# A change to a kernel

A Trainium2 kernel in raw Bass. Each change is traced through the code before it is run; then its result is given, and at the end why.

## The inputs

From the reference program:

~~~python
kernel_name = 'mk_perceiver_d1_seqx_r8_c2f74a'
~~~

The reference program's inputs, by name, type and shape:

~~~text
x: float32 [2, 32, 512]
ctx_4096: float32 [2, 512, 512]
fside_Bx32xSxS2_0: float32 [2, 32, 32, 512]
mask_BxSxS2_bk0: bool [2, 32, 512]
L0_xattn_Wq: float32 [512, 4096]
L0_xattn_Wk: float32 [512, 4096]
L0_xattn_Wv: float32 [512, 4096]
L0_xattn_Wo: float32 [4096, 512]
L0_attn_wq: float32 [512, 512]
L0_attn_bq: float32 [512]
L0_attn_wk: float32 [512, 512]
L0_attn_bk: float32 [512]
L0_attn_wv: float32 [512, 512]
L0_attn_bv: float32 [512]
L0_attn_wl: float32 [512, 512]
L0_attn_bl: float32 [512]
L0_ffn_w_gate: float32 [1376, 512]
L0_ffn_w_up: float32 [1376, 512]
L0_ffn_w_down: float32 [512, 1376]
~~~

## The kernel

This version passes the check below. Parts that the changes do not touch are left out, as marked.

~~~python
import concourse.bass as bass
from concourse import mybir
from contextlib import ExitStack
FP32 = mybir.dt.float32
BF16 = mybir.dt.bfloat16
INT32 = mybir.dt.int32
UINT8 = mybir.dt.uint8
ALU = mybir.AluOpType
ACT = mybir.ActivationFunctionType
AX = mybir.AxisListType
ABSMAX = bass.bass_isa.ReduceOp.absmax
MAX = bass.bass_isa.ReduceOp.max
P = 128
B, S, D = 2, 32, 512
KEYS = 512
ROWS = B * S
DH = 128
HG = 4
GROUPS = 32 // HG
DC = D // P
# ... lines 21 to 23 left out
INTER = 1376
HI = INTER // 2
IC = -(-HI // P)
ITAIL = HI - (IC - 1) * P
H_CUT = IC // 2 * P
HALF_D = D // 2
EPS = 1e-5
BIG = 1e30
RNE = 1.5 * 2.0 ** 23
QMAX = 127.0
RSQRT_SEED = float(0x5F3759DF - 2 ** 31)
def perceiver_layer(nc, x, wq, wk, wv, wo, ctx, fside, mask, awq, awk, awv, abq, abk, abv,
                    wgate, wup, wdown, wdown_tail, consts, out):
    stack = ExitStack()
    with stack:
        def sb(name, shape, dt=FP32):
            return stack.enter_context(nc.sbuf_tensor(name, shape, dt))
        def ps(name, shape, dt=FP32):
            return stack.enter_context(nc.psum_tensor(name, shape, dt))
        def sem(name):
            return stack.enter_context(nc.semaphore(name))
        def sems(name, n=2):
            return [sem(f"{name}{i}") for i in range(n)]
        W4 = HG * D
        wq_sb = [sb(f"wq_sb{s}", [P, W4]) for s in range(2)]
        wk_sb = [sb(f"wk_sb{s}", [P, W4]) for s in range(2)]
        wv_sb = [sb(f"wv_sb{s}", [P, W4]) for s in range(2)]
        wo_sb = [sb(f"wo_sb{s}", [P, W4]) for s in range(2)]
# ... lines 52 to 56 left out
        ident, fold, to_v, to_tok, swap = (const_sb[:, i, :] for i in range(5))
# ... lines 58 to 67 left out
        pv = sb("pv", [P, DC, HG, ROWS])
        pvf = pv[:, :, :, :].rearrange("p c h r -> p (c h r)")
        x_sb = pvf[:, 0:D]
        xn = pvf[:, D:2 * D]
# ... lines 72 to 77 left out
        bias_bc = [wo_sb[0][:, i * D:(i + 1) * D] for i in range(3)]
        stage = [sb(f"stage{s}", [P, 2 * IC * HALF_D]) for s in range(2)]
        mask_u8 = stage[1][:, 0:B * KEYS // 4].bitcast(UINT8).rearrange("p (b k) -> p b k", b=B)
        CW = -(-HI // 32) * 32
        chan_max = [sb(f"chan_max{s}", [P, CW]) for s in range(2)]
        chan_all = [sb(f"chan_all{s}", [P, CW]) for s in range(2)]
        chan_inv = sb("chan_inv", [P, CW // 32])
        gate_q = sb("gate_q", [P, DC, INTER], BF16)
        up_q = sb("up_q", [P, DC, INTER], BF16)
        down_q = sb("down_q", [P, 2, IC, D], BF16)
        gate_s = sb("gate_s", [P, HI])
        up_s = sb("up_s", [P, HI])
        down_s = sb("down_s", [P, HALF_D])
        q_scale = sb("q_scale", [P, 1])
        h_scale = sb("h_scale", [P, 1])
# ... lines 93 to 97 left out
        ps_s = ps("ps_s", [P, B, KEYS])
        ps_k = ps("ps_k", [P, 2, D])
        ps_v = ps("ps_v", [P, B, D])
        ps_qo = ps("ps_qo", [P, D])
        ps_out = ps("ps_out", [P, D])
        x_in, const_in, mask_in, ctx_in = (sem(n) for n in ("x_in", "const_in", "mask_in", "ctx_in"))
        ctx_low_in, side_low_in = sem("ctx_low_in"), sem("side_low_in")
        ctxT_ready, ctxT_copied = sems("ctxT_ready"), sems("ctxT_copied")
        wq_in, wk_in, wv_in, wo_in, fside_in = (sems(n) for n in ("wq_in", "wk_in", "wv_in", "wo_in", "fside_in"))
        bias_in = sem("bias_in")
        stage_in = sems("stage_in")
        out_written = sem("out_written")
        xT_ready, q_nat_ready, q_T_ready = sem("xT_ready"), sem("q_nat_ready"), sem("q_T_ready")
        k_nat_ready, k_T_ready, scores_ready, p_T_ready, pv_ready = (
            sems(n) for n in ("k_nat_ready", "k_T_ready", "scores_ready", "p_T_ready", "pv_ready"))
        o_nat_ready, o_T_ready, out_added = sem("o_nat_ready"), sem("o_T_ready"), sem("out_added")
        q_nat_copied, q_T_copied = sem("q_nat_copied"), sem("q_T_copied")
        k_nat_copied, k_T_copied, p_T_copied, pv_copied = (
            sems(n) for n in ("k_nat_copied", "k_T_copied", "p_T_copied", "pv_copied"))
        o_nat_copied = sem("o_nat_copied")
        qo_emptied = sem("qo_emptied")
        maskadd_ready, side_ready = sem("maskadd_ready"), sem("side_ready")
        biased, max_ready, exp_done, inv_ready, scale_ready, probs_ready = (
            sems(n) for n in ("biased", "max_ready", "exp_done", "inv_ready", "scale_ready", "probs_ready"))
        live_ready, live_reduced, live_flag = sem("live_ready"), sem("live_reduced"), sem("live_flag")
        chan_max_ready, chan_all_ready, piece_done, tail_zeroed = (
# ... lines 124 to 130 stand in the diff
        ctx_flat = ctx_sb[:, :, :, :].rearrange("p b c d -> p (b c d)")
        ctxT_flat = ctxT_sb[:, :, :, :].rearrange("p b c d -> p (b c d)")
        w_half = k_nat[:, :, :].rearrange("p j d -> p (j d)")[:, 0:D]
        x1 = k_nat[:, :, :].rearrange("p j d -> p (j d)")[:, D:2 * D]
        xn2 = k_T[:, :, :, :].rearrange("p b c r -> p (b c r)")[:, 0:D]
        hT = k_T[:, :, :, :].rearrange("p b c r -> p (b c r)")[:, D:2 * D].rearrange("p (c m) -> p c m", c=DC)
        hT_v = p_T[0]
        xn2n = prob[1][:, 1, :]
        k_pad = ctx_flat[:, 0:1024].rearrange("p (h e) -> p h e", e=32)
        q_pad = ctx_flat[:, 1024:2048].rearrange("p (h e) -> p h e", e=32)
        k_flip = ctx_flat[:, 2048:3072].rearrange("p (h r) -> p h r", r=32)
        q_flip = ctx_flat[:, 3072:4096].rearrange("p (h r) -> p h r", r=32)
        k_diag = ctxT_flat[:, 0:2048].rearrange("p (i q t) -> p i q t", i=16, q=4)
# ... lines 144 to 148 left out
        e_sb = pvf[:, 512:1024].rearrange("p (n t) -> p n t", t=32)
        e_flip = prob[0][:, 0, :].rearrange("p (n h) -> p n h", h=32)
        ctx_nat = prob[0][:, 1, :].rearrange("p (d h) -> p d h", h=32)
        x2 = prob[1][:, 0, :]
        xn3 = prob[1][:, 1, :]
        head_max = sb("head_max", [P, 16])
        head_inv = sb("head_inv", [P, 16])
# ... lines 156 to 180 stand in the diff
            at = c % (H_CUT // P)
            return v[:, at, :] if c1 is None else v[:, at:at + c1 - c, :]
        def pv_of(b):
            dst = pv[:, :, :, b * S:(b + 1) * S].rearrange("p c h q -> p (c h) q")
            return dst, ps_v[:, b, :].rearrange("p (x q) -> p x q", q=S)
        block = stack.enter_context(nc.Block())
        def low_kept(eng):
            eng.wait_ge(live_flag, 1)
            return eng.value_load(live_int[0:1, 0:1], min_val=0, max_val=1)
        def either(eng, flag, part):
            with eng.If(flag):
                part(0)
            with eng.Else():
                part(LOW)
        def pieces_of(eng, i, part):
            for turn in range(3):
                with eng.If(i == turn):
                    part(2 * turn)
        @block.sync
        def _(sp):
            def group_of(w, g):
                return w[bass.ds(g, 1)].rearrange("o p n -> (o p) n")
            def load(dst, src, arrived):
                sp.dma_start(dst, src).then_inc(arrived, 16)
            def load_next_side(g, slot, k0):
                for b in range(B):
                    sp.wait_ge(p_T_ready[b], g)
                load_side(g + 1, slot, k0)
            def load_front(g, slot, between=lambda: None):
                sp.wait_ge(q_nat_ready, g + 1)
                load(wq_sb[slot][:, :], group_of(wq, g + 2), wq_in[slot])
                between()
                for j in range(2):
                    sp.wait_ge(k_nat_ready[j], g + 1)
                load(wk_sb[slot][:, :], group_of(wk, g + 2), wk_in[slot])
            def load_side(g, slot, k0, k1=KEYS, arrived=None):
                src = group_of(fside, g).rearrange("p (b k) -> p b k", b=B)
                load(prob[slot][:, :, k0:k1], src[:, :, k0:k1], arrived or fside_in[slot])
            def load_back(g, slot):
                sp.wait_ge(o_nat_ready, g)
                load(wv_sb[slot][:, :], group_of(wv, g + 1), wv_in[slot])
                sp.wait_ge(out_added, g)
                load(wo_sb[slot][:, :], group_of(wo, g + 1), wo_in[slot])
            def load_piece(n):
                s = n % 2
# ... lines 226 to 241 stand in the diff
                load(mask_u8[h * S:(h + 1) * S, :, :], mask, mask_in)
            load(wq_sb[0][:, :], group_of(wq, 0), wq_in[0])
            load(ctx_sb[:, :, KC - 1, :], ctx[:, :, KC - 1, :], ctx_in)
            load(wk_sb[0][:, :], group_of(wk, 0), wk_in[0])
            load_side(0, 0, LOW)
            load(wq_sb[1][:, :], group_of(wq, 1), wq_in[1])
            kept = low_kept(sp)
            def loads(k0):
                if k0 < LOW:
                    for b in range(B):
                        load(ctx_sb[:, b, 0:KC - 1, :], ctx[:, b, 0:KC - 1, :], ctx_low_in)
                    load_side(0, 0, 0, LOW, side_low_in)
                load(wk_sb[1][:, :], group_of(wk, 1), wk_in[1])
                load(wv_sb[0][:, :], group_of(wv, 0), wv_in[0])
                load(wo_sb[0][:, :], group_of(wo, 0), wo_in[0])
                load_front(0, 0)
                load_side(1, 1, k0)
                load(wv_sb[1][:, :], group_of(wv, 1), wv_in[1])
                load(wo_sb[1][:, :], group_of(wo, 1), wo_in[1])
                with sp.Fori(0, 2) as i:
                    load_next_side(2 * i + 1, 0, k0)
                    load_front(2 * i + 1, 1)
                    with sp.If(i == 0):
# ... lines 265 to 267 left out
                    def second_piece():
                        with sp.If(i == 0):
                            load_piece(1)
                    load_front(2 * i + 2, 0, second_piece)
                    with sp.If(i == 1):
# ... lines 273 to 280 left out
            either(sp, kept, loads)
            sp.wait_ge(q_nat_ready, GROUPS - 1)
            load(wq_sb[0][:, :], awk, wq_in[0])
            for j in range(2):
                sp.wait_ge(k_nat_ready[j], GROUPS - 1)
            load(wk_sb[0][:, :], awq, wk_in[0])
            load_piece(4)
            sp.wait_ge(o_nat_ready, GROUPS - 1)
            load(wv_sb[0][:, :], awv, wv_in[0])
            sp.wait_ge(out_added, GROUPS - 1)
            for i, a in enumerate((abk, abq, abv)):
                load(bias_bc[i], a.partition_broadcast(P), bias_in)
            load_piece(5)
            sp.wait_ge(T["y_done"], 1)
            for half in range(2):
                sp.dma_start(out[:, half * HALF_D:(half + 1) * HALF_D],
                             y_sb[half * ROWS:(half + 1) * ROWS, :]).then_inc(out_written, 16)
            sp.wait_ge(out_written, 32)
        @block.gpsimd
        def _(pool):
# ... lines 301 to 305 left out
            nc.gpsimd.tensor_scalar(maskadd[:, :, :], mask_u8[:, :, :], -1.0, BIG, ALU.add, ALU.mult).then_inc(maskadd_ready, 1)
            kept = low_kept(pool)
            pool.wait_ge(maskadd_ready, 1)
            def side(g, slot, turn, k0, first=False):
                pool.wait_ge(fside_in[slot], 16 * (turn + 1))
                if first and k0 < LOW:
                    pool.wait_ge(side_low_in, 16)
# ... lines 313 to 330 stand in the diff
                with pool.Fori(0, GROUPS // 2 - 1) as i:
                    with pool.If(i == 2):
                        divide(1)
                    side(2 * i + 2, 0, i + 1, k0)
                    with pool.If(i == 1):
                        channel_max(1)
                    with pool.If(i == 2):
                        channel_max(2)
                    side(2 * i + 3, 1, i + 1, k0)
                    with pool.If(i == 0):
# ... lines 341 to 347 stand in the diff
            nc.gpsimd.memset(ctx_flat[:, 0:2048], 0.0).then_inc(T["pads_zeroed"], 1)
            nc.gpsimd.memset(ctxT_flat[:, 0:3712], 0.0).then_inc(T["pads_zeroed"], 1)
            pool.wait_ge(T["pads_zeroed"], 2)
# ... lines 351 to 362 stand in the diff
        def _(act):
            act.dma_start(const_sb[:, :, :], consts).then_inc(const_in, 16)
            for h in range(2, HG):
                act.dma_start(mask_u8[h * S:(h + 1) * S, :, :], mask).then_inc(mask_in, 16)
            def copy(dst, src):
                return nc.scalar.activation(dst, src, ACT.Copy)
            act.wait_ge(const_in, 16)
            copy(ident_bf[:, :], ident).then_inc(ident_bf_ready, 1)
            act.wait_ge(xT_ready, 1)
            copy(xT[:, :, :], ps_qo[:, 0:DC * ROWS].rearrange("p (c r) -> p c r", c=DC)).then_inc(qo_emptied, 1)
            def copy_context_T(n):
                c = KC - 1 - n
                for b in range(B):
                    act.wait_ge(ctxT_ready[b], n + 1)
                    copy(ctxT_sb[:, b, :, c * P:(c + 1) * P], ps_s[:, b, :].rearrange("p (m k) -> p m k", m=DC))\
                        .then_inc(ctxT_copied[b], 1)
            def exponentials(g, slot, k0):
                for b in range(B):
                    act.wait_ge(max_ready[b], g + 1)
                    p = prob[slot][:, b, k0:KEYS]
                    nc.scalar.activation(p, p, ACT.Exp, bias=row_negmax[:, b:b + 1],
                                         accum_out=row_sum[:, b:b + 1]).then_inc(exp_done[b], 1)
            def copy_q(g):
                act.wait_ge(q_nat_ready, g + 1)
                nc.scalar.activation(q_nat[:, :], ps_qo[:, 0:2 * DH], ACT.Copy, scale=q_scale[:, :]).then_inc(q_nat_copied, 1)
            def copy_q_T(g):
                act.wait_ge(q_T_ready, g + 1)
                copy(q_T[:, :, :].rearrange("p j r -> p (j r)"), ps_qo[:, 0:2 * P]).then_inc(q_T_copied, 1)
            def copy_k(g):
                for j in range(2):
                    act.wait_ge(k_nat_ready[j], g + 1)
                    copy(k_nat[:, j, :], ps_k[:, j, :]).then_inc(k_nat_copied[j], 1)
            def copy_k_T(g):
                for j in range(2):
                    act.wait_ge(k_T_ready[j], g + 1)
                    copy(*k_T_halves(j)).then_inc(k_T_copied[j], 1)
            def step(g, slot, k0, front=True, following=True):
                c0 = k0 // P
                for b in range(B):
                    act.wait_ge(p_T_ready[b], g)
                    copy(p_T[b][:, c0:KC, :].rearrange("p c m -> p (c m)"), ps_s[:, b, k0:KEYS]).then_inc(p_T_copied[b], 1)
                if front:
                    copy_q_T(g)
                for b in range(B):
                    act.wait_ge(pv_ready[b], g)
                    copy(*pv_of(b)).then_inc(pv_copied[b], 1)
# ... lines 409 to 411 left out
                act.wait_ge(o_nat_ready, g)
                copy(o_nat[:, :], ps_qo[:, 0:2 * DH]).then_inc(o_nat_copied, 1)
                act.wait_ge(o_T_ready, g)
                copy(o_T[:, :, :].rearrange("p j r -> p (j r)"), ps_qo[:, 0:2 * P]).then_inc(qo_emptied, 1)
# ... lines 416 to 426 left out
            def main(k0):
                for n in range(1, KC - k0 // P):
                    copy_context_T(n)
                exponentials(0, 0, k0)
                copy_q(1)
                with act.Fori(0, GROUPS // 2 - 1) as i:
                    step(2 * i + 1, 1, k0)
                    step(2 * i + 2, 0, k0)
# ... lines 435 to 451 stand in the diff
            nc.scalar.activation(e_sb, e_sb, ACT.Exp, scale=HD ** -0.5).then_inc(T["head_exp"], 1)
            act.wait_ge(T["v_flipped"], 1)
# ... lines 454 to 459 stand in the diff
                .then_inc(T["xqT_copied"], 1)
            act.wait_ge(T["tok_perm"], 1)
            copy(x2_tok[:, :], ps_out[:, 0:HALF_D]).then_inc(T["x2_tok_copied"], 1)
            for n in range(2):
                at = slice(n * HI // 2, (n + 1) * HI // 2)
                act.wait_ge(T["gate_scaled"], n + 1)
                nc.scalar.activation(sig[:, at], g_act[:, at], ACT.Silu).then_inc(T["sig_ready"], 1)
            act.wait_ge(T["hqT_ready"], 1)
            copy(h_T[:, 0:H_CUT // P, :], hq_ps(0, H_CUT // P)).then_inc(T["hqT_copied"], 1)
        @block.vector
        def _(dve):
            v = nc.vector
            count = [0]
            def link(ins):
                count[0] += 1
                ins.then_inc(dve_step, 1)
                dve.wait_ge(dve_step, count[0])
            def centre(dst, src):
                link(v.bn_stats(ln_stats[:, :], src))
                link(v.bn_aggr(ln_mv[:, :], ln_stats[:, :]))
                return v.tensor_scalar(dst, src, ln_mv[:, 0:1], None, ALU.subtract)
            def inverse_deviation(y):
                a, u, y0 = (ln_y[:, i:i + 1] for i in range(3))
                v1, v2 = ln_v[:, 0:1], ln_v[:, 1:2]
                link(v.tensor_scalar(v1, ln_mv[:, 1:2], EPS, (16.0 / 3.0) ** 2, ALU.add, ALU.mult))
                v.tensor_scalar(v2, ln_mv[:, 1:2], EPS, 4.0, ALU.add, ALU.mult)
                link(v.tensor_scalar(ln_i[:, :], v1.bitcast(INT32), 1, None, ALU.logical_shift_right))
                link(v.tensor_scalar(y0.bitcast(INT32), ln_i[:, :], -1.0, RSQRT_SEED, ALU.mult, ALU.add))
                link(v.scalar_tensor_tensor(out=a, in0=y0, scalar=v1, in1=y0, op0=ALU.mult, op1=ALU.mult))
                link(v.scalar_tensor_tensor(out=u, in0=a, scalar=10.0 / 3.0, in1=a, op0=ALU.subtract, op1=ALU.mult))
# ... lines 490 to 503 stand in the diff
                blocks = CW if n < 4 else HALF_D
                allmax = chan_all[s][:, 0:width]
# ... lines 506 to 513 stand in the diff
                inv = chan_inv[:, 0:blocks // 32, None]
                v.reciprocal(inv, flip.rearrange("p (j k) -> p j k", k=32)[:, :, 0:1]).then_inc(scale_step, 1)
                dve.wait_ge(scale_step, 3 * n + 3)
# ... lines 517 to 537 stand in the diff
                    p = prob[slot][:, b, k0:KEYS]
                    dve.wait_ge(scores_ready[b], g + 1)
                    v.scalar_tensor_tensor(out=p, in0=ps_s[:, b, k0:KEYS], scalar=DH ** -0.5, in1=p,
                                           op0=ALU.mult, op1=ALU.add).then_inc(biased[b], 1)
                    dve.wait_ge(biased[b], g + 1)
                    v.tensor_reduce(row_negmax[:, b:b + 1], p, AX.X, ALU.max, negate=True).then_inc(max_ready[b], 1)
                for b in range(B):
# ... lines 545 to 548 left out
                    v.scalar_tensor_tensor(out=row_scale[:, b:b + 1], in0=row_negmax[:, b:b + 1], scalar=0.1 * BIG,
                                           in1=row_inv[:, b:b + 1], op0=ALU.is_lt, op1=ALU.mult)\
                        .then_inc(scale_ready[b], 1)
                    dve.wait_ge(scale_ready[b], g + 1)
                    v.tensor_scalar(p, p, row_scale[:, b:b + 1], None, ALU.mult).then_inc(probs_ready[b], 1)
            dve.wait_ge(mask_in, 16 * HG)
            v.tensor_reduce(live[:, :], mask_u8[:, :, 0:LOW], AX.XY, ALU.max).then_inc(live_ready, 1)
            dve.wait_ge(x_in, 16 * 2)
            centre(xn, x_sb).then_inc(xn_ready, 1)
            inverse_deviation(q_scale[:, :]).then_inc(q_scale_ready, 1)
            for s in range(2):
                link(v.memset(chan_all[s][:, HI:CW], 1.0))
            kept = low_kept(dve)
            def finish(n):
                piece_scale(n)
                if n % 2 == 0:
                    piece_divide(n)
                    piece_round(n)
            def main(k0):
                softmax(0, 0, k0)
                with dve.Fori(0, GROUPS // 2 - 1) as i:
                    softmax(2 * i + 1, 1, k0)
                    with dve.If(i == 1):
                        finish(0)
                        piece_max(1)
                    with dve.If(i == 2):
                        piece_round(1)
                        piece_max(2)
                    softmax(2 * i + 2, 0, k0)
                    with dve.If(i == 0):
                        piece_max(0)
                    with dve.If(i == 1):
                        piece_scale(1)
                    with dve.If(i == 2):
                        finish(2)
                softmax(GROUPS - 1, 1, k0)
            either(dve, kept, main)
            piece_max(3)
# ... lines 587 to 598 stand in the diff
                                              op0=ALU.mult, op1=ALU.add)
# ... lines 600 to 622 stand in the diff
            dve.wait_ge(T["head_exp"], 1)
            v.transpose(e_flip.rearrange("p n h -> p (n h)"), e_sb.rearrange("p n t -> p (n t)")).then_inc(T["e_flipped"], 1)
            dve.wait_ge(T["v_flipped"], 1)
            for c in (0, 1):
                v.tensor_copy(v_diag[32 * c:32 * c + 32, :, c, 0:HD],
                              v_flip[32 * c:32 * c + 32, :, 0:16].rearrange("p d n -> p n d")).then_inc(T["v_diag_ready"], 1)
            piece_scale(5)
            dve.wait_ge(T["ctx_ready"], 1)
            cx = ps_qo[:, 0:16 * VW].rearrange("p (n e) -> p n e", e=VW)
            link(v.reciprocal(head_inv[:, :, None], cx[:, :, HD:VW]))
            link(v.tensor_tensor(out=ctx_pad[:, :, 0:16].rearrange("p d n -> p n d"), in0=cx[:, :, 0:HD],
                                 in1=head_inv[:, :, None].broadcast_to([P, 16, HD]), op=ALU.mult))
            link(v.transpose(ctx_nat.rearrange("p d h -> p (d h)"), ctx_pad.rearrange("p d r -> p (d r)")))
            dve.wait_ge(T["x1_copied"], 1)
            link(v.tensor_tensor(out=x2.rearrange("p (h d) -> p h d", d=HD), in0=x1.rearrange("p (h d) -> p h d", d=HD),
                                 in1=ctx_nat.rearrange("p d h -> p h d"), op=ALU.add))
            amax, sx, inv, f_scale, q_step = (tok[:, i:i + 1] for i in (0, 1, 2, 8, 9))
            link(centre(xn3, x2))
            v.tensor_reduce(amax, xn3, AX.X, ALU.max, apply_absolute_value=True)
            link(inverse_deviation(f_scale))
            link(v.tensor_scalar(sx, amax, f_scale, 1.0 / QMAX, ALU.mult, ALU.mult))
            link(v.tensor_scalar(sx, sx, 1e-8, None, ALU.max))
            link(v.reciprocal(inv, sx))
            v.tensor_copy(tok[:, 3:4], sx).then_inc(T["sx_ready"], 1)
# ... lines 647 to 657 stand in the diff
                at = slice(n * HQ, (n + 1) * HQ)
                v.scalar_tensor_tensor(out=g_act[:, at], in0=ps_k[:, n, 0:HQ], scalar=tok[:, 4:5], in1=gate_s[:, at],
                                       op0=ALU.mult, op1=ALU.mult).then_inc(T["gate_scaled"], 1)
            for n in range(2):
                at = slice(n * HQ, (n + 1) * HQ)
                dve.wait_ge(T["sig_ready"], n + 1)
                link(v.tensor_tensor(out=u_act[:, at], in0=sig[:, at], in1=up_s[:, at], op=ALU.mult))
                dve.wait_ge(T["up_ready"], n + 1)
                link(v.scalar_tensor_tensor(out=h_act[:, at], in0=ps_v[:, n, 0:HQ], scalar=tok[:, 4:5], in1=u_act[:, at],
                                            op0=ALU.mult, op1=ALU.mult))
            hm, hs, hinv = tok[:, 5:6], tok[:, 6:7], tok[:, 7:8]
            v.tensor_reduce(hm, h_act, AX.X, ALU.max, apply_absolute_value=True).then_inc(T["h_max_ready"], 1)
            dve.wait_ge(T["h_swapped"], 1)
            link(v.tensor_tensor(out=hs, in0=ps_s[:, 0, 0:1], in1=hm, op=ALU.max))
            link(v.tensor_scalar(hs, hs, 1.0 / QMAX, 1e-8, ALU.mult, ALU.max))
            link(v.reciprocal(hinv, hs))
            parts = (slice(0, H_CUT), slice(H_CUT, HI))
            for at in parts:
                v.tensor_scalar(h_act[:, at], h_act[:, at], hinv, RNE, ALU.mult, ALU.add).then_inc(T["h_stepped"], 1)
            for n, at in enumerate(parts):
                dve.wait_ge(T["h_stepped"], n + 1)
                v.tensor_scalar(h_bf[:, at], h_act[:, at], RNE, None, ALU.subtract).then_inc(T["h_q_ready"], 1)
            dve.wait_ge(T["hqT_ready"], 2)
            v.tensor_copy(h_T[:, H_CUT // P:IC - 1, :], hq_ps(H_CUT // P, IC - 1)).then_inc(T["hqT_copied"], 1)
            v.tensor_copy(h_T[0:ITAIL, IC - 1, :], hq_ps(IC - 1)[0:ITAIL, :]).then_inc(T["hqT_copied"], 1)
            dve.wait_ge(T["y_ready"], 1)
            link(v.scalar_tensor_tensor(out=y_sb, in0=ps_out[:, 0:HALF_D], scalar=hs, in1=down_s[:, :],
                                        op0=ALU.mult, op1=ALU.mult))
            v.tensor_tensor(out=y_sb, in0=y_sb, in1=x2_tok[:, :], op=ALU.add).then_inc(T["y_done"], 1)
        @block.tensor
        def _(pe):
            mm = nc.tensor.matmul
            tr = nc.tensor.transpose
            def lo(half):
                return slice(half * ROWS, (half + 1) * ROWS)
            pe.wait_ge(const_in, 16)
            pe.wait_ge(x_in, 16 * 2)
            mm(ps_out[:, :], ident[0:ROWS, :], x_sb[0:ROWS, :], start=True, stop=True)
# ... lines 696 to 699 left out
            def queries(g, slot, turn):
                pe.wait_ge(wq_in[slot], 16 * (turn + 1))
# ... lines 702 to 711 left out
            def keys_side(g, slot, turn):
                pe.wait_ge(wk_in[slot], 16 * (turn + 1))
# ... lines 714 to 719 left out
            def keys_side_T(g):
                for j in range(2):
                    pe.wait_ge(k_nat_copied[j], g + 1)
                for m in range(DC):
                    for j in range(2):
                        at = (m % 2) * 2 * P + j * P
# ... lines 726 to 751 left out
            def values(g, slot, turn, j):
# ... lines 753 to 762 left out
                if j:
                    last.then_inc(o_nat_ready, 1)
# ... lines 765 to 769 left out
            def output(g, slot, turn, j):
# ... lines 771 to 777 left out
                if j:
                    last.then_inc(out_added, 1)
            def step(g, turn, slot, back_turn, k0, front=True, following=None):
# ... lines 781 to 797 left out
                if following is not None:
                    queries(g + 1, 1 - slot, following)
                output(*back, 1)
            def context_T(n):
                c = KC - 1 - n
                for b in range(B):
                    if n:
                        pe.wait_ge(ctxT_copied[b], n)
                    for m in range(DC):
                        last = tr(ps_s[:, b, m * P:(m + 1) * P], ctx_sb[:, b, c, m * P:(m + 1) * P], ident)
# ... lines 808 to 816 left out
            def main(k0):
# ... lines 818 to 826 left out
                with pe.Fori(0, GROUPS // 2 - 1) as i:
                    step(2 * i + 1, i, 1, i, k0, following=i + 1)
                    step(2 * i + 2, i + 1, 0, i, k0, following=i + 1)
                step(GROUPS - 1, GROUPS // 2 - 1, 1, GROUPS // 2 - 1, k0)
                step(GROUPS, None, 0, GROUPS // 2 - 1, k0, front=False)
            either(pe, kept, main)
            pe.wait_ge(T["half_copied"], 1)
# ... lines 834 to 853 stand in the diff
            pe.wait_ge(T["q_flipped"], 1)
            pe.wait_ge(T["k_diag_ready"], 4)
            for i in range(16):
                c = i % 4
                last = mm(ps_s[32 * c:32 * c + 32, 1, (i // 4) * P:(i // 4 + 1) * P], q_flip[:, :, i],
                          k_diag[:, i, :, :].rearrange("p q t -> p (q t)"), start=True, stop=True)
            last.then_inc(T["head_scores"], 1)
            project(wv_sb, hT_v, ps_v[:, 0, :], range(2, DC)).then_inc(T["v_ready"], 1)
            pe.wait_ge(T["e_flipped"], 1)
# ... lines 863 to 867 left out
            last.then_inc(T["ctx_ready"], 1)
            pe.wait_ge(T["sx_ready"], 1)
            for half in range(2):
                mm(ps_out[lo(half), 0:HALF_D], to_tok[:, lo(half)], x2[:, half * HALF_D:(half + 1) * HALF_D], start=True, stop=True)
            mm(ps_out[:, HALF_D:HALF_D + 1], to_tok, tok[:, 3:4], start=True, stop=True).then_inc(T["tok_perm"], 1)
            pe.wait_ge(T["xq_ready"], 1)
            pe.wait_ge(ident_bf_ready, 1)
            xq_ps = ps_s[:, 1, 0:256].bitcast(BF16)
            for c in range(DC):
                last = tr(xq_ps[:, c * P:(c + 1) * P], xq_bf[:, c * P:(c + 1) * P], ident_bf[:, :])
            last.then_inc(T["xqT_ready"], 1)
            pe.wait_ge(T["xqT_copied"], 1)
            HQ = HI // 2
            pe.wait_ge(piece_done, 4)
            for n in range(2):
                for w, dst, done in ((gate_q, ps_k, "gate_ready"), (up_q, ps_v, "up_ready")):
                    for c in range(DC):
                        for half in range(2):
                            at = half * HI + n * HQ
                            last = mm(dst[lo(half), n, 0:HQ], xq_T[:, c, :], w[:, c, at:at + HQ], start=c == 0, stop=c == DC - 1)
                    last.then_inc(T[done], 1)
# ... lines 889 to 898 left out
            pe.wait_ge(piece_done, 6)
# ... lines 900 to 958 left out
~~~

## The check

Each version is built for the chip and then run in the instruction-level simulator with its race detector on. The run must end, and the outputs must be finite and agree with the reference within bounds. A version can fail by a data race, a semaphore race, a deadlock, NaN or inf, wrong values, a read of memory that it has not written, or a refusal by the build. The simulator fills memory that was never written with NaN and refuses most reads of bytes that still belong to an earlier tile.

## Change 1, to the kernel above

~~~diff
--- before.py
+++ after.py
@@ -124,7 +124,8 @@
             sem(n) for n in ("chan_max_ready", "chan_all_ready", "piece_done", "tail_zeroed"))
         inv_filled, scaled_on_pool, scaled_on_dve, scale_step = (
             sem(n) for n in ("inv_filled", "scaled_on_pool", "scaled_on_dve", "scale_step"))
-        dve_step = sem("dve_step")
+        dve_step, act_step = sem("dve_step"), sem("act_step")
+        scales_copied = sem("scales_copied")
         xn_ready, q_scale_ready = sem("xn_ready"), sem("q_scale_ready")
         ident_bf_ready = sem("ident_bf_ready")
         t = {}
@@ -156,25 +157,46 @@
         tok = sb("tok", [P, 12])
         g_act, u_act = wq_sb[1][:, 0:HI], wq_sb[1][:, HI:2 * HI]
         sig, h_act = wk_sb[1][:, 0:HI], wk_sb[1][:, HI:2 * HI]
-        x2_tok, y_sb = wv_sb[1][:, 0:HALF_D], wv_sb[1][:, HALF_D:D]
-        xq_bf = wv_sb[1][:, D:D + D // 2].bitcast(BF16)
-        xq_T = wv_sb[1][:, 2 * D:2 * D + DC * ROWS // 2].bitcast(BF16).rearrange("p (c m) -> p c m", c=DC)
-        h_bf = wo_sb[1][:, 0:HI // 2].bitcast(BF16)
-        h_T = wo_sb[1][:, HI:HI + IC * P // 2].bitcast(BF16).rearrange("p (c m) -> p c m", c=IC)
+        xq_bf = wq_sb[1][:, 2 * HI:2 * HI + D // 2].bitcast(BF16)
+        at = 2 * HI + D // 2
+        xq_T = wq_sb[1][:, at:at + DC * ROWS // 2].bitcast(BF16).rearrange("p (c m) -> p c m", c=DC)
+        h_bf = wk_sb[1][:, 2 * HI:2 * HI + HI // 2].bitcast(BF16)
+        x2_tok, y_sb = wo_sb[0][:, 3 * D:3 * D + HALF_D], wo_sb[0][:, 3 * D + HALF_D:4 * D]
+        h_T = ctx_flat[:, 2048:2048 + IC * P // 2].bitcast(BF16).rearrange("p (c m) -> p c m", c=IC)
         T = {}
         for n in ("half_copied x1_ready x1_copied xn2_ready hT_ready hT_copied hTv_ready hTv_copied k_ready q_ready "
                   "v_ready pads_zeroed k_flipped k_diag_ready q_flipped v_flipped v_diag_ready head_scores "
-                  "xn2n_ready h_stepped shifted head_exp e_flipped ctx_ready x2_ready sx_ready tok_perm xq_ready xqT_ready xqT_copied gate_ready "
+                  "h_scale_ready xn2n_ready h_stepped shifted head_exp e_flipped ctx_ready x2_ready sx_ready tok_perm xq_ready xqT_ready xqT_copied gate_ready "
                   "up_ready gate_scaled sig_ready h_max_ready h_swapped h_q_ready hqT_ready hqT_copied "
                   "y_ready y_done x2_tok_copied").split():
             T[n] = sem("t_" + n)
         def k_T_halves(bank):
             dst = k_T[:, :, 2 * bank:2 * bank + 2, :].rearrange("p b c (h q) -> p b (c h) q", q=S)
             return dst, ps_k[:, bank, :].rearrange("p (x b q) -> p b x q", b=B, q=S)
-        def piece_views(n):
-            width, chunks = (HI, DC) if n < 4 else (HALF_D, 2 * IC)
-            w = stage[n % 2][:, 0:chunks * width].rearrange("p (c o) -> p c o", c=chunks)
-            return w, chan_max[n % 2][:, 0:width][:, None, :].broadcast_to([P, chunks, width])
+        def piece_parts(n):
+            if n < 4:
+                return [stage[n % 2][:, 0:DC * HI].rearrange("p (c o) -> p c o", c=DC)]
+            if n == 4:
+                return [stage[0][:, :].rearrange("p (c o) -> p c o", c=2 * IC)]
+            return [buf[1][:, 0:IC * HALF_D].rearrange("p (c o) -> p c o", c=IC) for buf in (wv_sb, wo_sb)]
+        def piece_scaling(eng, n, done):
+            for w in piece_parts(n):
+                inv = chan_max[n % 2][:, 0:w.shape[2]][:, None, :].broadcast_to([P, w.shape[1], w.shape[2]])
+                eng.tensor_tensor(out=w, in0=w, in1=inv, op=ALU.mult).then_inc(done, 1)
+        def scale_rows(n):
+            rows, width = slice(ROWS * (n % 2), ROWS * (n % 2) + ROWS), HI if n < 4 else HALF_D
+            return (gate_s, up_s, down_s)[n // 2][rows, :], chan_all[n % 2][rows, 0:width]
+        def piece_integers(n):
+            h = n % 2
+            if n < 4:
+                return [(gate_q, up_q)[n // 2][:, :, h * HI:(h + 1) * HI]]
+            dst = down_q[:, :, :, h * HALF_D:(h + 1) * HALF_D]
+            return [dst.rearrange("p h c o -> p (h c) o")] if n == 4 else [dst[:, i] for i in range(2)]
+        def tail_rows(n):
+            parts = piece_parts(n)
+            if n == 4:
+                return [parts[0][:, IC - 1, :], parts[0][:, 2 * IC - 1, :]]
+            return [w[:, IC - 1, :] for w in parts]
         def hq_ps(c, c1=None):
             bank = ps_qo[:, :] if c < H_CUT // P else ps_s[:, 1, :]
             v = bank[:, 0:H_CUT // 2].bitcast(BF16).rearrange("p (c m) -> p c m", m=P)
@@ -226,16 +248,16 @@
                 if n == 1:
                     sp.wait_ge(maskadd_ready, 1)
                     sp.wait_ge(live_ready, 1)
-                if n >= 2:
+                if 2 <= n < 5:
                     sp.wait_ge(piece_done, n - 1)
                 if n < 4:
                     load(stage[s][:, 0:DC * HI], (wgate, wup)[n // 2][n % 2], stage_in[s])
-                else:
-                    dst = stage[s][:, :].rearrange("p (h c n) -> p h c n", h=2, c=IC)
-                    sp.wait_ge(tail_zeroed, n - 3)
-                    for h in range(2):
-                        load(dst[:, h, 0:IC - 1, :], wdown[n % 2, :, h], stage_in[s])
-                    load(dst[0:ITAIL, :, IC - 1, :], wdown_tail[n % 2], stage_in[s])
+                    return
+                sp.wait_ge(tail_zeroed, 2 * (n - 3))
+                for h in range(2):
+                    w = piece_parts(4)[0][:, h * IC:(h + 1) * IC, :] if n == 4 else piece_parts(5)[h]
+                    load(w[:, 0:IC - 1, :], wdown[n % 2, :, h], stage_in[s])
+                    load(w[0:ITAIL, IC - 1, :], wdown_tail[n % 2][:, h], stage_in[s])
             for half in range(2):
                 load(x_sb[half * ROWS:(half + 1) * ROWS, :], x, x_in)
             for h in range(2):
@@ -313,18 +335,20 @@
                 p = prob[slot][:, :, k0:KEYS]
                 nc.gpsimd.tensor_tensor(out=p, in0=p, in1=maskadd[:, :, k0:KEYS], op=ALU.add).then_inc(side_ready, 1)
             def zero_tail(n):
-                pool.wait_ge(piece_done, n - 1)
-                z = stage[n % 2][:, :].rearrange("p (h c n) -> p h c n", h=2, c=IC)
-                nc.gpsimd.memset(z[:, :, IC - 1, :], 0.0).then_inc(tail_zeroed, 1)
+                if n == 4:
+                    pool.wait_ge(piece_done, 3)
+                for i, rows in enumerate(tail_rows(n)):
+                    if n == 5:
+                        pool.wait_ge((o_nat_ready, out_added)[i], GROUPS)
+                    nc.gpsimd.memset(rows, 0.0).then_inc(tail_zeroed, 1)
             def channel_max(n):
                 w = HI if n < 4 else HALF_D
-                pool.wait_ge(chan_max_ready, n + 1 if n < 5 else 7)
+                pool.wait_ge(chan_max_ready, n + 1)
                 nc.gpsimd.partition_all_reduce(chan_all[n % 2][:, 0:w], chan_max[n % 2][:, 0:w], P, ABSMAX)\
                     .then_inc(chan_all_ready, 1)
             def divide(n):
                 pool.wait_ge(inv_filled, n + 1)
-                w, inv = piece_views(n)
-                nc.gpsimd.tensor_tensor(out=w, in0=w, in1=inv, op=ALU.mult).then_inc(scaled_on_pool, 1)
+                piece_scaling(nc.gpsimd, n, scaled_on_pool)
             def main(k0):
                 side(0, 0, 0, k0, first=True)
                 side(1, 1, 0, k0)
@@ -341,7 +365,7 @@
                         channel_max(0)
             either(pool, kept, main)
             zero_tail(4)
-            pool.wait_ge(tail_zeroed, 1)
+            pool.wait_ge(tail_zeroed, 2)
             channel_max(3)
             pool.wait_ge(pv_ready[1], GROUPS)
             pool.wait_ge(chan_all_ready, 4)
@@ -351,12 +375,11 @@
             for c in range(4):
                 nc.gpsimd.memset(v_diag[32 * c:32 * c + 32, :, c, HD:VW], 1.0).then_inc(T["pads_zeroed"], 1)
             pool.wait_ge(T["pads_zeroed"], 6)
+            zero_tail(5)
             divide(3)
             channel_max(4)
-            zero_tail(5)
-            pool.wait_ge(inv_filled, 5)
-            w, inv = piece_views(4)
-            nc.gpsimd.tensor_tensor(out=w, in0=w, in1=inv, op=ALU.mult).then_inc(scaled_on_dve, 1)
+            divide(4)
+            pool.wait_ge(scales_copied, 1)
             channel_max(5)
             divide(5)
         @block.scalar
@@ -435,17 +458,31 @@
                 step(GROUPS - 1, 1, k0, following=False)
                 step(GROUPS, None, k0, front=False, following=False)
             either(act, kept, main)
+            def copy_scales(n):
+                act.wait_ge(scale_step, 3 * n + 1)
+                copy(*scale_rows(n)).then_inc(scales_copied, 1)
+            def round_piece(n):
+                act.wait_ge(scaled_on_pool, (2, 3, 5)[n - 3])
+                for w, dst in zip(piece_parts(n), piece_integers(n)):
+                    act_steps[0] += 1
+                    nc.scalar.activation(w, w, ACT.Copy, bias=RNE).then_inc(act_step, 1)
+                    act.wait_ge(act_step, act_steps[0])
+                    last = nc.scalar.activation(dst, w, ACT.Copy, bias=-RNE)
+                last.then_inc(piece_done, 1)
+            act_steps = [0]
             act.wait_ge(out_added, GROUPS)
             copy(w_half, ps_out[:, :]).then_inc(T["half_copied"], 1)
             act.wait_ge(T["hT_ready"], 1)
-            copy(hT[:, 2:DC, :], ps_v[:, 1, 0:2 * P].rearrange("p (c m) -> p c m", c=2)).then_inc(T["hT_copied"], 1)
+            copy(hT[:, :, :], ps_v[:, 0, :].rearrange("p (c m) -> p c m", c=DC)).then_inc(T["hT_copied"], 1)
+            act.wait_ge(T["h_scale_ready"], 1)
+            nc.scalar.activation(xn2n, xn2, ACT.Copy, scale=h_scale[:, :]).then_inc(T["xn2n_ready"], 1)
             act.wait_ge(T["x1_ready"], 1)
             act.wait_ge(T["xn2_ready"], 1)
             copy(x1, ps_s[:, 0, :]).then_inc(T["x1_copied"], 1)
             act.wait_ge(T["hTv_ready"], 1)
             copy(hT_v[:, :, :], ps_out[:, :].rearrange("p (c m) -> p c m", c=DC)).then_inc(T["hTv_copied"], 1)
             act.wait_ge(T["k_flipped"], 1)
-            for q in (2, 3):
+            for q in range(4):
                 copy(k_diag[32 * q:32 * q + 32, :, q, :],
                      k_flip[32 * q:32 * q + 32, :, 0:16].rearrange("p t i -> p i t")).then_inc(T["k_diag_ready"], 1)
             act.wait_ge(T["shifted"], 1)
@@ -454,6 +491,9 @@
             for c in (2, 3):
                 copy(v_diag[32 * c:32 * c + 32, :, c, 0:HD],
                      v_flip[32 * c:32 * c + 32, :, 0:16].rearrange("p d n -> p n d")).then_inc(T["v_diag_ready"], 1)
+            for n in (3, 4, 5):
+                copy_scales(n)
+                round_piece(n)
             act.wait_ge(T["xqT_ready"], 1)
             copy(xq_T[:, :, :].rearrange("p c (q i) -> p c q i", i=16),
                  ps_s[:, 1, 0:256].bitcast(BF16).rearrange("p (c q r) -> p c q r", c=DC, q=4)[:, :, :, 0:16])\
@@ -490,14 +530,20 @@
                 link(v.scalar_tensor_tensor(out=y0, in0=u, scalar=5.0, in1=y0, op0=ALU.add, op1=ALU.mult))
                 link(v.scalar_tensor_tensor(out=a, in0=y0, scalar=v2, in1=y0, op0=ALU.mult, op1=ALU.mult))
                 return v.scalar_tensor_tensor(out=y, in0=a, scalar=3.0, in1=y0, op0=ALU.subtract, op1=ALU.mult)
-            def piece_max(n, part=None):
+            def piece_max(n):
                 s = n % 2
-                dve.wait_ge(stage_in[s], 16 * (n // 2 + 1) if n < 4 else 16 * 5)
-                w, _ = piece_views(n)
-                width = w.shape[2]
-                at = slice(0, width) if part is None else slice(part * width // 2, (part + 1) * width // 2)
-                v.tensor_reduce(chan_max[s][:, at], w[:, :, at].rearrange("p c o -> p o c"), AX.X, ALU.max,
+                dve.wait_ge(stage_in[s], {4: 16 * 6, 5: 16 * 6}.get(n, 16 * (n // 2 + 1)))
+                w = piece_parts(n)[0]
+                v.tensor_reduce(chan_max[s][:, 0:w.shape[2]], w.rearrange("p c o -> p o c"), AX.X, ALU.max,
                                 apply_absolute_value=True).then_inc(chan_max_ready, 1)
+            def last_piece_max(part):
+                dve.wait_ge(stage_in[1], 16 * (2 + 2 * (part + 1)))
+                got = chan_max[1][:, part * HALF_D:(part + 1) * HALF_D]
+                link(v.tensor_reduce(got, piece_parts(5)[part].rearrange("p c o -> p o c"), AX.X, ALU.max,
+                                     apply_absolute_value=True))
+                if part:
+                    v.tensor_tensor(out=chan_max[1][:, 0:HALF_D], in0=chan_max[1][:, 0:HALF_D], in1=got, op=ALU.max)\
+                        .then_inc(chan_max_ready, 1)
             def piece_scale(n):
                 s, h = n % 2, n % 2
                 width = HI if n < 4 else HALF_D
@@ -506,8 +552,8 @@
                 dve.wait_ge(chan_all_ready, n + 1)
                 v.tensor_scalar(allmax, allmax, 1.0 / QMAX, 1e-8, ALU.mult, ALU.max).then_inc(scale_step, 1)
                 dve.wait_ge(scale_step, 3 * n + 1)
-                scale = (gate_s, gate_s, up_s, up_s, down_s, down_s)[n]
-                v.tensor_copy(scale[ROWS * h:ROWS * h + ROWS, :], allmax[ROWS * h:ROWS * h + ROWS, :])
+                if n < 3:
+                    v.tensor_copy(*scale_rows(n))
                 flip = chan_max[s][:, 0:blocks]
                 v.transpose(flip, chan_all[s][:, 0:blocks]).then_inc(scale_step, 1)
                 dve.wait_ge(scale_step, 3 * n + 2)
@@ -517,21 +563,12 @@
                 v.transpose(flip.rearrange("p (j k) -> p j k", k=32), inv.broadcast_to([P, blocks // 32, 32]))\
                     .then_inc(inv_filled, 1)
             def piece_divide(n):
-                w, inv = piece_views(n)
                 dve.wait_ge(inv_filled, n + 1)
-                v.tensor_tensor(out=w, in0=w, in1=inv, op=ALU.mult).then_inc(scaled_on_dve, 1)
+                piece_scaling(v, n, scaled_on_dve)
             def piece_round(n):
-                w, _ = piece_views(n)
-                h = n % 2
-                if h:
-                    dve.wait_ge(scaled_on_pool, n // 2 + 1)
-                else:
-                    dve.wait_ge(scaled_on_dve, n // 2 + 1)
-                if n < 4:
-                    dst = (gate_q, up_q)[n // 2][:, :, h * HI:(h + 1) * HI]
-                else:
-                    dst = down_q[:, :, :, h * HALF_D:(h + 1) * HALF_D].rearrange("p h c o -> p (h c) o")
-                v.tensor_scalar(dst, w, RNE, RNE, ALU.add, ALU.subtract).then_inc(piece_done, 1)
+                dve.wait_ge(scaled_on_pool if n % 2 else scaled_on_dve, n // 2 + 1)
+                v.tensor_scalar(piece_integers(n)[0], piece_parts(n)[0], RNE, RNE, ALU.add, ALU.subtract)\
+                    .then_inc(piece_done, 1)
             def softmax(g, slot, k0):
                 dve.wait_ge(side_ready, g + 1)
                 for b in range(B):
@@ -587,12 +624,8 @@
             piece_scale(3)
             dve.wait_ge(T["x1_ready"], 1)
             centre(xn2, ps_s[:, 0, :]).then_inc(T["xn2_ready"], 1)
-            link(inverse_deviation(h_scale[:, :]))
-            dve.wait_ge(T["hT_ready"], 1)
-            v.tensor_copy(hT[:, 0:2, :], ps_v[:, 0, 0:2 * P].rearrange("p (c m) -> p c m", c=2)).then_inc(T["hT_copied"], 1)
-            v.tensor_scalar(xn2n, xn2, h_scale[:, :], None, ALU.mult).then_inc(T["xn2n_ready"], 1)
+            inverse_deviation(h_scale[:, :]).then_inc(T["h_scale_ready"], 1)
             piece_max(4)
-            piece_round(3)
             def biased_heads(dst, src, bias):
                 return v.scalar_tensor_tensor(out=dst[:, :, 0:HD], in0=src.rearrange("p (h d) -> p h d", d=HD),
                                               scalar=h_scale[:, :], in1=bias.rearrange("p (h d) -> p h d", d=HD),
@@ -600,23 +633,20 @@
             dve.wait_ge(bias_in, 48)
             dve.wait_ge(T["pads_zeroed"], 6)
             dve.wait_ge(T["k_ready"], 1)
+            dve.wait_ge(T["h_scale_ready"], 1)
             link(biased_heads(k_pad, ps_k[:, 0, :], bias_bc[0]))
             v.transpose(k_flip.rearrange("p h r -> p (h r)"), k_pad.rearrange("p h e -> p (h e)")).then_inc(T["k_flipped"], 1)
-            dve.wait_ge(T["k_flipped"], 1)
-            for q in (0, 1):
-                v.tensor_copy(k_diag[32 * q:32 * q + 32, :, q, :],
-                              k_flip[32 * q:32 * q + 32, :, 0:16].rearrange("p t i -> p i t")).then_inc(T["k_diag_ready"], 1)
-            piece_scale(4)
+            last_piece_max(0)
             dve.wait_ge(T["q_ready"], 1)
             link(biased_heads(q_pad, ps_k[:, 1, :], bias_bc[1]))
             v.transpose(q_flip.rearrange("p h r -> p (h r)"), q_pad.rearrange("p h e -> p (h e)")).then_inc(T["q_flipped"], 1)
-            piece_max(5, part=0)
+            piece_scale(4)
             dve.wait_ge(T["head_scores"], 1)
             sc = ps_s[:, 1, :].rearrange("p (n t) -> p n t", t=32)
             link(v.tensor_reduce(head_max[:, :], sc, AX.X, ALU.max))
             v.tensor_tensor(out=e_sb, in0=sc, in1=head_max[:, :, None].broadcast_to([P, 16, 32]),
                             op=ALU.subtract).then_inc(T["shifted"], 1)
-            piece_max(5, part=1)
+            last_piece_max(1)
             dve.wait_ge(T["v_ready"], 1)
             link(v.tensor_tensor(out=v_nat, in0=ps_v[:, 0, :], in1=bias_bc[2], op=ALU.add))
             v.transpose(v_flip, v_nat.rearrange("p (t d) -> p d t", d=HD)).then_inc(T["v_flipped"], 1)
@@ -647,11 +677,9 @@
             link(v.tensor_tensor(out=q_step, in0=f_scale, in1=inv, op=ALU.mult))
             link(v.tensor_scalar(xn3, xn3, q_step, RNE, ALU.mult, ALU.add))
             v.tensor_scalar(xq_bf, xn3, RNE, None, ALU.subtract).then_inc(T["xq_ready"], 1)
-            piece_round(4)
             dve.wait_ge(T["tok_perm"], 1)
             dve.wait_ge(T["x2_tok_copied"], 1)
             link(v.tensor_copy(tok[:, 4:5], ps_out[:, HALF_D:HALF_D + 1]))
-            piece_round(5)
             HQ = HI // 2
             for n in range(2):
                 dve.wait_ge(T["gate_ready"], n + 1)
@@ -834,20 +862,21 @@
             mm(ps_s[:, 0, :], fold, w_half, start=True, stop=True).then_inc(T["x1_ready"], 1)
             pe.wait_ge(T["xn2_ready"], 1)
             for c in range(DC):
-                last = tr(ps_v[:, c // 2, c % 2 * P:(c % 2 + 1) * P], xn2[:, c * P:(c + 1) * P], ident)
+                last = tr(ps_v[:, 0, c * P:(c + 1) * P], xn2[:, c * P:(c + 1) * P], ident)
             last.then_inc(T["hT_ready"], 1)
             def project(buf, src, dst, chunks):
                 for c in chunks:
                     last = mm(dst, src[:, c, :], buf[0][:, c * D:(c + 1) * D], start=c == 0, stop=c == DC - 1)
                 return last
-            for have, got, buf, dst, done in ((2, wq_in, wq_sb, ps_k[:, 0, :], "k_ready"), (2, wk_in, wk_sb, ps_k[:, 1, :], "q_ready")):
-                pe.wait_ge(got[0], 16 * (GROUPS // 2 + 1))
-                pe.wait_ge(T["hT_copied"], have)
-                project(buf, hT, dst, range(DC)).then_inc(T[done], 1)
+            pe.wait_ge(wq_in[0], 16 * (GROUPS // 2 + 1))
+            pe.wait_ge(T["hT_copied"], 1)
+            project(wq_sb, hT, ps_k[:, 0, :], range(DC)).then_inc(T["k_ready"], 1)
             pe.wait_ge(T["xn2n_ready"], 1)
             for c in range(DC):
                 last = tr(ps_out[:, c * P:(c + 1) * P], xn2n[:, c * P:(c + 1) * P], to_v)
             last.then_inc(T["hTv_ready"], 1)
+            pe.wait_ge(wk_in[0], 16 * (GROUPS // 2 + 1))
+            project(wk_sb, hT, ps_k[:, 1, :], range(DC)).then_inc(T["q_ready"], 1)
             pe.wait_ge(wv_in[0], 16 * (GROUPS // 2 + 1))
             pe.wait_ge(T["hTv_copied"], 1)
             project(wv_sb, hT_v, ps_v[:, 0, :], range(2))
~~~

### Trace

1. Hunks in order.
- Semaphores: adds `act_step` and `scales_copied`.
- Views: `xq_bf`, `xq_T` move to `wq_sb[1]`; `h_bf` to `wk_sb[1]`; `x2_tok`, `y_sb` to `wo_sb[0]`; `h_T` to `ctx_flat`. Adds `piece_parts`, where piece 5 now lives in `wv_sb[1]` and `wo_sb[1]`, plus `piece_scaling`, `scale_rows`, `piece_integers` and `tail_rows`.
- Sync engine: the `piece_done` wait covers only `2 <= n < 5`; pieces 4 and 5 use four loads each on `stage_in`.
- GpSimd: `zero_tail` makes two memsets; `zero_tail(5)` moves ahead of `divide(3)`; `divide(4)` increments `scaled_on_pool`.
- ScalarE: copies all of `hT`, `xn2n`, all four `k_diag` quadrants and the scales of pieces 3 to 5, and rounds those pieces.
- VectorE: `last_piece_max` replaces `piece_max(5, part)`; `piece_round(3)`, `(4)`, `(5)` leave, as do two `k_diag` copies.
- TensorE: all of `hT` goes into `ps_v` bank 0; the query projection moves after the `hTv` transposes.

2. Sizes. HI = 688, IC = 6, ITAIL = 688 - 640 = 48, H_CUT = 384. A half of piece 5 takes 6 * 256 = 1536 of 2048 columns. `xq_bf` is `wq_sb[1]` 1376:1632 and `xq_T` 1632:1760; `h_bf` is `wk_sb[1]` 1376:1720. `x2_tok` and `y_sb` fill `wo_sb[0]` 1536:2048, while the biases fill 0:1536. `h_T` is 2048:2432 of `ctx_flat`, over `k_flip`, whose readers finish long before the quantised activations exist. No overlap here.

3. Does piece 5 overwrite live weights? Pool waits `(o_nat_ready, out_added)[i], GROUPS` before each memset, and the sync engine waits `tail_zeroed, 2 * (n - 3)`, which is 4 for piece 5. Two increments come from `zero_tail(4)` and two from `zero_tail(5)`. The last users of `wv_sb[1]` and `wo_sb[1]` belong to group 31, which those counts cover.

4. `stage_in` totals. Buffer 0: pieces 0 and 2 give 32, then four loads give 96, matching `4: 16 * 6`. Buffer 1: 32, then 96. `last_piece_max(0)` waits for 64 and part 1 for 96. All four loads of piece 5 are issued with no wait between them and share `stage_in[1]`. Can 64 be met by a mixture? The Trainium skill's DMA page says completion is not FIFO per issuing engine, and that two DMAs in flight on one semaphore can fill each other's count. By that rule, increments of the `h = 1` loads can help meet 64 before the `h = 0` data has landed. This stays a real weakness: a read of `wv_sb[1]` not firmly ordered behind its load. Whether the simulator models such out-of-order increments on one queue is not shown.

5. `scaled_on_pool`: `divide(1)` gives 1, `divide(3)` 2, `divide(4)` 3, `divide(5)` two more, 5. ScalarE waits 2, 3, 5 and VectorE's `piece_round(1)` waits 1. `piece_done` reaches 3 from VectorE and then 4, 5, 6 from ScalarE, in agreement with TensorE's 4 and 6.

6. `chan_all[1]` reuse. `channel_max(5)` writes it after `pool.wait_ge(scales_copied, 1)`, so `copy_scales(3)` has read it. The transpose that also reads it precedes `inv_filled` 4, which `divide(3)` on Pool awaits. That reuse is guarded.

7. `chan_max[1]` reuse. After `piece_scale(3)` it holds the reciprocals for piece 3, and `divide(3)` on Pool reads `chan_max[1][:, 0:688]` through `piece_scaling`. On VectorE, `last_piece_max(0)` writes `got = chan_max[1][:, 0:256]`. What orders that write after the Pool read?
- Before the change, `zero_tail(5)` waited for `piece_done` 4, which followed `piece_round(3)`, which waited `scaled_on_pool` 2. VectorE itself ran `piece_round(3)` before reaching piece 5's maximum. Both paths ordered it.
- Both are gone. Pool now runs `zero_tail(5)` and then `divide(3)`, so `tail_zeroed` reaches 4 and the piece 5 loads go out without `divide(3)` having completed.

8. Is there another path? VectorE's waits between `piece_scale(3)` and that write are `x1_ready`, `stage_in[0]` 96, `bias_in` 48, `pads_zeroed` 6, `k_ready`, `h_scale_ready`, the `dve_step` links and `stage_in[1]` 64. `pads_zeroed` 6 is reached before `zero_tail(5)`. `stage_in[0]` 96 rests on `piece_done` 3 and `tail_zeroed` 2. `k_ready` rests on `hT_copied` and `wq_in[0]`. None depends on `scaled_on_pool` 2. ScalarE does wait for that count in `round_piece(3)`, but only after the `v_diag` copies, and those need a VectorE transpose that comes after this write.

9. Does something later close it? `piece_scale(4)` waits `chan_all_ready` 5, which follows `divide(3)` on Pool, but it stands after `last_piece_max(0)`. So the write to columns 0:256 and the Pool read of the same bytes are unordered. `divide(3)` covers 4 * 688 = 2752 elements per partition, at about 2.6 cycles each near 6 µs, comparable with the time of the piece 5 loads, so the two can also overlap in time. If the write comes first, piece 3 is multiplied by raw maxima.

10. Remaining places. `xn2n` on ScalarE waits `h_scale_ready`; VectorE waits on it itself before `biased_heads`. ScalarE copies all of `hT` after `hT_ready`, and TensorE waits `hT_copied` 1. `k_diag_ready` still reaches 4. The value projection reuses `ps_v` bank 0 only after `hTv_copied`, which follows the `hT` copy on ScalarE. The in-place RNE add and its reader are separated by `act_step`.

11. Weighing. The unordered write of `chan_max[1]` by `last_piece_max(0)` against `divide(3)`'s read is certain in the ordering graph. The shared count of 64 on `stage_in[1]` is a second fault, which may be reported as a semaphore race or as a data race on `wv_sb[1]`. The forecast is a data race, with a semaphore race the main alternative.

Verdict before the run: it fails with a data race (chance of passing: 6 in 100).

### Result

The version failed with a semaphore race.

~~~text
SemaphoreRace: DVE (I-1216) waits for semaphore $122 stage_in1 >= 64, which can be met by SP (I-322) (incremented it to 48), SP (I-323) (incremented it to 64) and also by SP (I-324) (incremented it to 80), SP (I-325) (incremented it to 96): on hardware the wait may pass after either.
~~~

## Trying a fix

Step 4 found it: DVE's wait for 64 on `stage_in1` counts I-322 and I-323, while I-324 and I-325 can fill it. Each half needs its own semaphore. Steps 7 to 9 found a second fault: `last_piece_max(0)` must await `scaled_on_pool` 2.

~~~diff
--- before.py
+++ after.py
@@ -126,5 +126,5 @@
             sem(n) for n in ("inv_filled", "scaled_on_pool", "scaled_on_dve", "scale_step"))
         dve_step, act_step = sem("dve_step"), sem("act_step")
-        scales_copied = sem("scales_copied")
+        scales_copied, last_in = sem("scales_copied"), sem("last_in")
         xn_ready, q_scale_ready = sem("xn_ready"), sem("q_scale_ready")
         ident_bf_ready = sem("ident_bf_ready")
@@ -257,6 +257,7 @@
                 for h in range(2):
                     w = piece_parts(4)[0][:, h * IC:(h + 1) * IC, :] if n == 4 else piece_parts(5)[h]
-                    load(w[:, 0:IC - 1, :], wdown[n % 2, :, h], stage_in[s])
-                    load(w[0:ITAIL, IC - 1, :], wdown_tail[n % 2][:, h], stage_in[s])
+                    arrived = last_in if n == 5 and h else stage_in[s]
+                    load(w[:, 0:IC - 1, :], wdown[n % 2, :, h], arrived)
+                    load(w[0:ITAIL, IC - 1, :], wdown_tail[n % 2][:, h], arrived)
             for half in range(2):
                 load(x_sb[half * ROWS:(half + 1) * ROWS, :], x, x_in)
@@ -538,5 +539,7 @@
                                 apply_absolute_value=True).then_inc(chan_max_ready, 1)
             def last_piece_max(part):
-                dve.wait_ge(stage_in[1], 16 * (2 + 2 * (part + 1)))
+                dve.wait_ge((stage_in[1], last_in)[part], (16 * 4, 16 * 2)[part])
+                if part == 0:
+                    dve.wait_ge(scaled_on_pool, 2)
                 got = chan_max[1][:, part * HALF_D:(part + 1) * HALF_D]
                 link(v.tensor_reduce(got, piece_parts(5)[part].rearrange("p c o -> p o c"), AX.X, ALU.max,
~~~

`stage_in[1]` now ends at 64 and `last_in` at 32, so each wait counts every increment of its half. The `scaled_on_pool` wait orders Pool's read of `chan_max[1]` before the maxima overwrite it. `divide(3)` needs only `inv_filled` 4 and finished groups, all earlier on VectorE, so no cycle arises. Counts 3 to 5 follow that wait through `inv_filled`. The remaining risks are one more semaphore and a fault resting on left-out view lines. Chance of passing: 82 in 100.

The patched version passed the check.

The pass confirms that the patched version satisfies the race detector and the output check; it was not run on a chip. Separate totals cure the reported race. The `scaled_on_pool` wait was not tested alone; it gives up any overlap of `divide(3)` with the first maximum. The forecast's "needs only `inv_filled` 4 and finished groups" is false. Among other waits, Pool first also waits for `piece_done` 3, which VectorE has signalled by then, and for `chan_all_ready` 4 and `pads_zeroed` 6, which VectorE has itself waited for before the new wait. The conclusion that no cycle arises stands.

## Why change 1 failed

The deciding rule is in the Trainium skill's DMA page: loads from one queue need not complete in issue order, each engine posts its own +1, and in-flight DMAs sharing a semaphore can fill each other's count. Before the change, piece 5 was awaited only at 80, the full count.

A chip can be harmed: by the same page, the maximum may read `wv_sb[1]` before its data has landed.

The trace in hindsight. Step 4 reached the reported fault, but left the matter on "Whether the simulator models such out-of-order increments on one queue is not shown". The check's own list names semaphore races, and a wait at a partial total that later increments can also meet fits that description. Step 11 ranked it second, behind the `chan_max[1]` race. In `last_piece_max(0)` the wait on `stage_in[1]` precedes the write of `got`, so the ambiguous wait is met before that write executes.

Steps 7 to 9 traced the missing order between `divide(3)`'s read and that write. No message reports this race, but the printed waits support it. Step 11's "certain" order fault says nothing about which report comes first.

Step 3 misnames the last group: `GROUPS = 32 // HG` is 8, so the last users of `wv_sb[1]` and `wo_sb[1]` belong to group 7, not 31. Its conclusion stands, since the waits use `GROUPS`.

To carry over. When a change splits one DMA wait into partial waits on a semaphore shared by loads in flight together, check whether later loads can also meet the smaller count. The full total of everything issued or a semaphore per part identifies which data has landed. A partial count does so too where the loads it leaves out are ordered after the wait, or after the increments that it counts.
